# A change to a kernel

A Trainium2 kernel in raw Bass. Each change is traced through the code before it is run; then its result is given, and at the end why.

## The inputs

The reference program's inputs, by name, type and shape:

~~~text
L0_attn_u: float32 [1, 2048, 256]
L0_attn_W_in: float32 [1160, 256]
L0_attn_conv_w: float32 [640, 4]
L0_attn_conv_b: float32 [640]
L0_attn_dt_bias: float32 [8]
L0_attn_A_log: float32 [8]
L0_attn_D_param: float32 [8]
L0_attn_norm_w: float32 [512]
L0_attn_W_out: float32 [256, 512]
L0_ffn_W_q: float32 [256, 128]
L0_ffn_keys: float32 [2, 64, 64]
L0_ffn_down_embed: float32 [512, 256]
L0_ffn_up_embed: float32 [512, 256]
L0_ffn_gate_w: float32 [256, 1024]
L0_ffn_up_w: float32 [256, 1024]
L0_ffn_down_w: float32 [1024, 256]
~~~

## The kernel

This version passes the check below. Parts that the changes do not touch are left out, as marked.

~~~python
import concourse.bass as bass
from concourse import mybir
from contextlib import ExitStack
SEQ, DM, P = 2048, 256, 128
TILES = SEQ // P
GT = 4
BLOCKS = TILES // GT
BT = GT * P
AG = 2
GROUPS = TILES // AG
AT = AG * P
KD = DM // P
# ... lines 13 to 17 left out
DI, NH, HD, NS, TAPS = 512, 8, 64, 64, 4
CC = DI // P
XBC = DI + 2 * NS
CONVC = XBC // P
# ... lines 22 to 27 left out
def program(nc, A):
    fp32, bf16, f32r = mybir.dt.float32, mybir.dt.bfloat16, mybir.dt.float32r
    i32, u32 = mybir.dt.int32, mybir.dt.uint32
    HI, LO = 0, 1
# ... lines 32 to 34 left out
    with ctx:
# ... lines 36 to 43 left out
        def part(layer, *shape, split=False):
            pool = "workr" if split else "work"
            n = 1
            for d in shape:
                n *= d
            at = used.get((layer, pool), 0)
            used[layer, pool] = at + n
            assert at + n <= WORK[pool], (layer, pool, at + n)
            v = (workr if split else work)[:, at:at + n]
            names = "abcd"[:len(shape)]
            if len(shape) == 1:
                return v
            return v.rearrange(f"p ({' '.join(names)}) -> p {' '.join(names)}", **dict(zip(names, shape)))
# ... lines 57 to 67 left out
        wo = sb("wo", [P, CC, DM])
# ... lines 69 to 74 left out
        ident, tri_incl, tri_after, ones = cst[:, 0, :], cst[:, 1, :], cst[:, 2, :], cst[:, 3, :]
        after_hi = sb("after_hi", [P, P], f32r)
# ... lines 77 to 116 left out
        TTs = part("ffn", 2, BT, split=True)[0:NSEL, :, :]
# ... lines 118 to 121 left out
        coefs = part("ffn", 2, 2, BT, split=True)
        TG = part("ffn", 2, BT)
        gu = part("ffn", 2, BT)
        gus = part("ffn", 2, 2, BT, split=True)
# ... lines 126 to 132 stand in the diff
        TC = part("att", 2, AT)
        xc = part("att", 2, CC, AT)
        xB = part("att", AT)
        BTt = part("att", 2, AT)[0:NS, :, :]
        CTt = part("att", 2, AT)[0:NS, :, :]
        sp = part("att", 6, AG * NH)
        dt = part("att", 2, AG, NH)
        a = part("att", 2, AG, NH)
        decays = part("att", 2, 3, AG, NH)
        xtok = part("att", DI)
        xdt = part("att", 2, DI)
        xdd = part("att", DI)
        Btok = part("att", NS)
        Tz = part("att", 2, DI)
        CBm = part("att", P)
        y1 = part("att", 2, DI)
        ss = part("att", 2, AG)
        ygT = part("att", CC, P)
        Lx = part("att", 2, NH, P)
        obuf = part("att", AG, DM)
# ... lines 153 to 164 left out
        bank = [ctx.enter_context(nc.psum_tensor(f"bank{n}", [P, 512], fp32)) for n in range(8)]
# ... lines 166 to 192 left out
        def nth(n):
            return n + CREDIT
# ... lines 195 to 232 left out
        def split_lo(eng, unit, who, weights, done):
            for n, (name, t, by) in enumerate(weights):
                if by == who:
                    eng.wait_ge(w_hi, done + n + 1)
                    unit.tensor_tensor(flat(t, LO), stage[name], flat(t, HI).bitcast(fp32), ALU.subtract).then_inc(w_lo, 1)
        @block.sync
        def _(sync):
# ... lines 240 to 250 left out
            sync.dma_start(wo[:, :, :], A["wo"]).then_inc(in_o, 16)
# ... lines 252 to 263 left out
        def _(dve):
# ... lines 265 to 297 left out
            def normalized(i, S, xn, tiles):
                dve.wait_ge(S["hps"], nth(i * (KD if tiles == GT else 1)))
                for g in range(tiles):
                    v.tensor_scalar(xn[:, g, :], x[:, ds(i * tiles + g, 1), :].rearrange("p a d -> p (a d)"),
                                    mv[:, ds(i * tiles + g, 1), 0:1].rearrange("p a b -> p (a b)"), rstd[:, ds(i * tiles + g, 1)],
                                    ALU.subtract, ALU.mult).then_inc(S["xn"], 1)
# ... lines 304 to 308 left out
            def transposed_lo(i, S, dst):
                for k in range(KD):
                    dve.wait_ge(S["h"], nth(i * KD + (k + 1)))
# ... lines 312 to 314 left out
            def routing(i, S, part):
# ... lines 316 to 366 left out
                elif part == 5:
# ... lines 368 to 381 left out
                    v.tensor_tensor(TT[:, :, NKEY:NKEY + XKEYS], rx[:, :, 0:XKEYS],
                                    zlog[:, :].unsqueeze(2).to_broadcast([P, GT, XKEYS]), ALU.subtract).then_inc(S["tt"], 1)
# ... lines 384 to 403 left out
            def experts(i, S, c):
# ... lines 405 to 409 left out
                if c == EC - 1:
                    dve.wait_ge(S["ge"], nth(i * (EC + 1) + EC))
                    dve.wait_ge(S["rbps"], nth(i + 1))
                    v.tensor_tensor(E[:, c % 2, :], E[:, c % 2, :], bank[6][:, :], ALU.add).then_inc(S["ge"], 1)
# ... lines 414 to 416 left out
            def query_lo(i, S):
                dve.wait_ge(S["tts"], nth(i + 1))
                v.tensor_tensor(TTs[:, LO, :], bank[6][0:NSEL, :], TTs[:, HI, :].bitcast(fp32), ALU.subtract).then_inc(S["ttl"], 1)
# ... lines 420 to 423 left out
            def ffn_block(i, S, more):
# ... lines 425 to 431 left out
                for g in range(GT):
# ... lines 433 to 435 left out
                    v.scalar_tensor_tensor(x[:, t, :], bank[4 + g // 2][:, DM * (g % 2):DM * (g % 2 + 1)], 0.25, x[:, t, :],
                                           ALU.mult, ALU.add).then_inc(S["out"], 1)
# ... lines 438 to 467 left out
            v.tensor_copy(after_hi[:, :], tri_after).then_inc(prep, 1)
            v.memset(hist[:, :, :], 0.0).then_inc(prep, 1)
# ... lines 470 to 479 left out
            dve.wait_ge(ffn_s[0]["out"], nth(TILES))
            split_lo(dve, v, "v", SPLITS_A, len(SPLITS))
            dve.wait_ge(in_o, 16)
            for k in range(CC):
                v.tensor_scalar(wo[:, k, :], wo[:, k, :], normw[:, k:k + 1], None, ALU.mult).then_inc(prep, 1)
# ... lines 485 to 488 left out
            raw, ab, u1, s1, s2, pl = (sp[:, n, :] for n in range(6))
            SOFTPLUS = 5 + (SERIES - 1) + 3
# ... lines 491 to 509 left out
            def conv(f, q, p, between=None):
                c = CORDER[p]
                dst = xB[:, :] if c == CC else xc[:, q, c, :]
                dve.wait_ge(S["u"], nth(f * CONVC + (p + 1)))
                for k in range(TAPS - 2, -1, -1):
                    if k < TAPS - 2:
                        ch.wait(last)
                    w = v.scalar_tensor_tensor(dst, U[:, p % 2, k:k + AT], convw[:, c, k:k + 1], dst, ALU.mult, ALU.add)
                    if k:
                        last = ch.do(w)
                    else:
                        w.then_inc(S["conv"], 1)
                    if between:
                        between()
            def conv_silu(f, q, p):
                c = CORDER[p]
                dve.wait_ge(S["tc"], nth(f * CONVC + (p + 1)))
                if c < CC:
                    v.scalar_tensor_tensor(xc[:, q, c, :], TC[:, p % 2, :], 1.0, xc[:, q, c, :], ALU.add, ALU.mult).then_inc(S["xc"], 1)
                    return
                ch.do(v.scalar_tensor_tensor(BTt[:, q, :], TC[0:NS, p % 2, :], 1.0, xB[0:NS, :], ALU.add, ALU.mult))
                v.scalar_tensor_tensor(CTt[:, q, :], TC[NS:P, p % 2, :], 1.0, xB[NS:P, :], ALU.add, ALU.mult).then_inc(S["xc"], 1)
# ... lines 532 to 536 left out
                        if self.last is not None:
                            ch.wait(self.last)
                        self.last = self.step(self.n, *self.args)
                        self.n += 1
# ... lines 541 to 565 stand in the diff
            def gated(k, g):
                dve.wait_ge(S["ydps"], nth(k))
                dve.wait_ge(S["yoff"], nth(k))
                v.tensor_tensor(y1[:, g, :], y1[:, g, :], bank[6][:, :], ALU.add).then_inc(S["yadd"], 1)
                dve.wait_ge(S["yadd"], nth(k))
                dve.wait_ge(S["sz"], nth(k))
                v.tensor_tensor(y1[:, g, :], y1[:, g, :], Tz[:, g, :], ALU.mult).then_inc(S["yg"], 1)
            def raw_dt(f):
                dve.wait_ge(S["dtps"], nth(f + 1))
                v.tensor_tensor(raw.rearrange("p (g h) -> p g h", h=NH),
                                bank[3][:, 0:AG * NH].rearrange("p (g h) -> p g h", h=NH),
                                dtb.unsqueeze(1).to_broadcast([P, AG, NH]), ALU.add).then_inc(S["raw"], 1)
                dve.wait_ge(S["raw"], nth(f + 1))
                v.scalar_tensor_tensor(ab, raw, -1.0, raw, ALU.mult, ALU.max).then_inc(S["ab"], 1)
            def step_sizes(f, q):
                v.tensor_tensor(a[:, q, :, :], dt[:, q, :, :], negA[:, :].unsqueeze(1).to_broadcast([P, AG, NH]), ALU.mult)\
                    .then_inc(S["a"], 1)
            def step_sizes_lo(f, q):
                dve.wait_ge(S["ahi"], nth(f + 1))
                v.tensor_tensor(asplit[:, q, LO, :], a[:, q, :, :].rearrange("p g h -> p (g h)"),
                                asplit[:, q, HI, :].bitcast(fp32), ALU.subtract).then_inc(S["alo"], 1)
            def variance(step, q):
                if step == 0:
                    return ch.do(v.tensor_scalar(varc[:, 0:AG], ss[:, q, :], 0.25 / DI, RMS_EPS, ALU.mult, ALU.add))
                return rsqrt(step - 1, varc[:, 0:AG], varc[:, AG:2 * AG], 0.5)
            def residual(b, between=None):
                dve.wait_ge(S["o"], nth(b * AG + AG))
                for g in range(AG):
                    v.scalar_tensor_tensor(x[:, b * AG + g, :], obuf[:, g, :], varc[:, AG + g:AG + g + 1], x[:, b * AG + g, :],
                                           ALU.mult, ALU.add).then_inc(S["x1"], 1)
# ... lines 596 to 612 stand in the diff
                sizes = Steps(softplus, SOFTPLUS if front else 0, f, r)
                def chains():
# ... lines 615 to 655 stand in the diff
            normalized(0, S, xn_a, AG)
            lo_of(0, 0)
            raw_dt(0)
            sizes = Steps(softplus, SOFTPLUS, 0, 0)
            conv(0, 0, 0, sizes)
            conv(0, 0, 1, sizes)
            conv_silu(0, 0, 0)
            while sizes.n < sizes.count:
# ... lines 664 to 685 stand in the diff
                norm()
            ch.wait()
            residual(GROUPS - 1)
            dve.wait_ge(S["x1"], nth(TILES))
            ffn(1)
        @block.scalar
        def _(act):
            s = nc.scalar
            credit(act, "act")
            def hidden(i, S, f):
# ... lines 696 to 698 left out
                s.activation(TG[:, f % 2, :], bank[pair("F", f)][:, :], ACT.Tanh, scale=0.5).then_inc(S["tg"], 1)
            def hidden_hi(i, S, f):
# ... lines 701 to 703 left out
                s.activation(gus[:, HI, f % 2, :], gu[:, f % 2, :], ACT.Copy).then_inc(S["guh"], 1)
            def experts(i, S, c):
# ... lines 706 to 710 left out
                s.activation(TP[:, c % 2, :], bank[pair("E", c)][:, :], ACT.Tanh, scale=0.5).then_inc(S["tp"], 1)
            def experts_hi(i, S, c):
# ... lines 713 to 715 left out
                s.activation(coefs[:, HI, c % 2, :], coef[:, c % 2, :], ACT.Copy).then_inc(S["coh"], 1)
            def scores(i, S, part):
                if part == 0:
                    act.wait_ge(S["rps"], nth(i + 1))
                    act.wait_ge(S["rtps"], nth(i))
                    s.activation(rT[:, :], bank[6][:, :], ACT.Copy).then_inc(S["rT"], 1)
                elif part == 1:
                    act.wait_ge(S["rtps"], nth(i + 1))
                    act.wait_ge(S["tt"], nth(i))
                    s.activation(rtok[:, :, :].rearrange("p g k -> p (g k)"), bank[7][:, :], ACT.Copy).then_inc(S["rtok"], 1)
# ... lines 726 to 731 left out
                else:
                    act.wait_ge(S["ttps"], nth(i + 1))
                    act.wait_ge(S["rbps"], nth(i))
                    s.activation(TTs[:, HI, :], bank[6][0:NSEL, :], ACT.Copy).then_inc(S["tts"], 1)
                    act.wait_ge(S["ddps"], nth(i + 1))
                    act.wait_ge(S["dps"], nth(i * EC))
                    s.activation(DDs[:, :], bank[7][0:NSEL - 1, :], ACT.Copy).then_inc(S["dds"], 1)
# ... lines 739 to 757 left out
            def ffn(L):
                S = ffn_s[L]
                for side in range(2):
                    with act.Fori(0, BLOCKS // 2) as j:
                        i = j + side * (BLOCKS // 2)
                        for k in range(KD):
                            act.wait_ge(S["hps"], nth(i * KD + (k + 1)))
                            s.activation(hT[:, HI, k, ds(i * BT, BT)], bank[k][:, :], ACT.Copy).then_inc(S["h"], 1)
# ... lines 766 to 780 left out
            def split_hi(weights):
                for name, t, _ in weights:
                    act.wait_ge(in_w[name], 16)
                    s.activation(flat(t, HI), stage[name], ACT.Copy).then_inc(w_hi, 1)
# ... lines 785 to 788 left out
            act.wait_ge(ffn_s[0]["out"], nth(TILES))
            split_hi(SPLITS_A)
            S = att_s
            def hi_of(f, q):
                act.wait_ge(S["hps"], nth(f + 1))
                s.activation(hTb[:, q, HI, :], bank[0][:, :], ACT.Copy).then_inc(S["h"], 1)
            def conv_in(f, q, p):
                c = CORDER[p]
# ... lines 797 to 808 stand in the diff
                act.wait_ge(S["xc"], nth(f * CONVC + (p - 1)))
                s.activation(TC[:, p % 2, :], xB[:, :] if c == CC else xc[:, q, c, :], ACT.Tanh).then_inc(S["tc"], 1)
# ... lines 811 to 817 stand in the diff
                    act.wait_ge(S["ydps"], nth(k - 2))
                    s.activation(Lx[:, g, 4 * n:4 * n + 4, :].rearrange("p h l -> p (h l)"), bank[4 + n][:, :], ACT.Exp)\
                        .then_inc(S["lx"], 1)
            def tokens(k):
                act.wait_ge(S["xps"], nth(k))
                act.wait_ge(S["xdt"], nth(k - 1))
                s.activation(xtok[:, :], bank[2][:, :], ACT.Copy).then_inc(S["xt"], 1)
                act.wait_ge(S["cbm"], nth(k))
                act.wait_ge(S["stps"], nth(k - 1))
                s.activation(Btok[:, :], bank[7][:, P:P + NS], ACT.Copy).then_inc(S["bt"], 1)
            def gated_t(k):
                act.wait_ge(S["ytps"], nth(k))
                act.wait_ge(S["ss"], nth(k))
                s.activation(ygT[:, :, :].rearrange("p c t -> p (c t)"), bank[2][:, :], ACT.Copy).then_inc(S["yt"], 1)
# ... lines 832 to 838 stand in the diff
                    .then_inc(S["ss"], 1)
            def sizes(f):
                act.wait_ge(S["ab"], nth(f + 1))
                s.activation(sp[:, 2, :], sp[:, 1, :], ACT.Exp, scale=-1.0).then_inc(S["eu"], 1)
            def sizes_hi(f, q):
                act.wait_ge(S["a"], nth(f + 1))
                s.activation(asplit[:, q, HI, :], a[:, q, :, :].rearrange("p g h -> p (g h)"), ACT.Copy).then_inc(S["ahi"], 1)
            def chunk_decays(f, q):
# ... lines 847 to 914 stand in the diff
            gp = nc.gpsimd
            credit(pool, "pool")
            def lo(u, i, S):
                kind, n, j = unit(u, i)
                if kind == "F":
                    pool.wait_ge(S["guh"], nth(j * FC + (n + 1)))
                    gp.tensor_tensor(gus[:, LO, n % 2, :], gu[:, n % 2, :], gus[:, HI, n % 2, :].bitcast(fp32), ALU.subtract)\
                        .then_inc(S["gul"], 1)
                else:
                    pool.wait_ge(S["coh"], nth(j * EC + (n + 1)))
                    gp.tensor_tensor(coefs[:, LO, n % 2, :], coef[:, n % 2, :], coefs[:, HI, n % 2, :].bitcast(fp32), ALU.subtract)\
                        .then_inc(S["col"], 1)
            def coefficients(i, S, c):
# ... lines 928 to 930 left out
                gp.tensor_tensor(coef[:, c % 2, :], TP[:, c % 2, :], E[:, c % 2, :], ALU.mult).then_inc(S["coef"], 1)
# ... lines 932 to 938 left out
            def ffn(L):
                if L == 0:
                    split_lo(pool, gp, "p", SPLITS, 0)
                with pool.Fori(0, BLOCKS) as i:
# ... lines 943 to 955 stand in the diff
                gp.tensor_tensor(hb(xdt[:, g, :]), hb(xtok[:, :]), per_head(dt[:, q, g, :]), ALU.mult).then_inc(S["xdt"], 1)
                pool.wait_ge(S["xdt"], nth(k))
                pool.wait_ge(S["decays"], nth(b + 1))
                pool.wait_ge(S["stps"], nth(k - 1))
                gp.tensor_tensor(hb(xdd[:, :]), hb(xdt[:, g, :]), per_head(decays[:, q, 1, g, :]), ALU.mult).then_inc(S["xdd"], 1)
            def decayed(k, q, g):
# ... lines 962 to 989 stand in the diff
            credit(pe, "pe")
            def mm(out, pairs):
                for n, (lhsT, rhs) in enumerate(pairs):
                    last = nc.tensor.matmul(out, lhsT, rhs, start=n == 0, stop=n == len(pairs) - 1)
                return last
# ... lines 995 to 999 left out
            def split3(lhsT, rhs):
                return [(lhsT(a), rhs(b)) for a, b in ((HI, HI), (HI, LO), (LO, HI))]
            def cols(t, g):
                return t[:, P * g:P * (g + 1)]
            def ffn(L):
                S = ffn_s[L]
                with pe.Fori(0, BLOCKS) as i:
                    pe.wait_ge(S["xn"], nth(i * GT + GT))
                    for k in range(KD):
                        pe.wait_ge(S["hl"], nth(i * KD + (k - 1)))
                        transposes([(cols(bank[k], g), cols(xn[:, g, :], k)) for g in range(GT)]).then_inc(S["hps"], 1)
                    pe.wait_ge(S["hl"], nth(i * KD + KD))
# ... lines 1012 to 1027 left out
            def raw_scores(i, S):
                pe.wait_ge(S["dds"], nth(i))
                pe.wait_ge(S["ttl"], nth(i))
                mm(bank[6][:, :], [(keys[:, :], qT[:, ds(i * BT, BT)])]).then_inc(S["rps"], 1)
# ... lines 1032 to 1057 left out
            def products(u, i, S, more):
# ... lines 1059 to 1078 left out
                mm(bank[b + 1][:, :], [(sel[:, n, :], TTs[:, w, :]) for w in (HI, LO)]).then_inc(S["lps"], 1)
                if n >= 2:
                    pe.wait_ge(S["ge"], nth(j * (EC + 1) + (n - 1)))
                mm(bank[6 + n % 2][:, :], [(selb[:, n, :], DDs[:, :])]).then_inc(S["dps"], 1)
                mm(bank[b][:, :], [p for k in range(KD) for p in split3(
                    lambda q: cols(de[:, q, k, :], n), lambda q: h(q, k))]).then_inc(S["pps"], 1)
                if n == EC - 1:
                    pe.wait_ge(S["ge"], nth(j * (EC + 1) + n))
                    mm(bank[6][:, :], [(sel[:, EC, :], TTs[:, w, :]) for w in (HI, LO)]).then_inc(S["rbps"], 1)
# ... lines 1088 to 1106 left out
            pe.wait_ge(prep, 5 + CC)
            def hk(q, w, k, g=None):
                return hTb[:, q, w, AT * k:AT * (k + 1)] if g is None else hTb[:, q, w, AT * k + P * g:AT * k + P * (g + 1)]
            def transposed(f):
                pe.wait_ge(S["xn"], nth(f * AG + AG))
                pe.wait_ge(S["u"], nth(f * CONVC))
                transposes([(cols(bank[0], AG * k + g), cols(xn_a[:, g, :], k)) for k in range(KD) for g in range(AG)])\
# ... lines 1114 to 1149 stand in the diff
                transposes([(bank[7][:, P:P + NS], cols(BTt[:, q, :], g))]).then_inc(S["cbps"], 1)
            def states(k, q, g):
                pe.wait_ge(S["state"], nth(k - 1))
                pe.wait_ge(S["lx"], nth(2 * k - 1))
                mm(bank[4][:, :], [(cols(CTt[:, q, :], g), state[:, :])]).then_inc(S["offps"], 1)
                pe.wait_ge(S["lx"], nth(2 * k))
                pe.wait_ge(S["bt"], nth(k))
                pe.wait_ge(S["xdd"], nth(k))
                mm(bank[5][0:NS, :], [(Btok[:, :], xdd[:, :])]).then_inc(S["stps"], 1)
            def within(k, q, g):
                pe.wait_ge(S["m"], nth(k))
                pe.wait_ge(S["xdt"], nth(k))
                pe.wait_ge(S["yadd"], nth(k - 1))
                for c in range(CC):
                    nc.tensor.matmul(cols(bank[6], c), cols(xc[:, q, c, :], g), diagD[:, c, :],
                                     start=c == 0, stop=False, skip_group_check=True)
                for h in range(NH):
# ... lines 1167 to 1234 stand in the diff
    import concourse.bacc as bacc
    from concourse.bass_utils import run_bass_kernel_spmd
    pre = "L0_attn_"
    w = {k: np.asarray(v) for k, v in inputs.items()}
# ... lines 1239 to 1245 left out
    small = np.concatenate([
        w[pre + "conv_w"].reshape(CONVC, P, TAPS).transpose(1, 0, 2).reshape(P, CONVC * TAPS),
        w[pre + "conv_b"].reshape(CONVC, P).T, w[pre + "norm_w"].reshape(CC, P).T,
        np.broadcast_to(w[pre + "dt_bias"], (P, NH)), np.broadcast_to(w[pre + "A_log"], (P, NH)),
# ... lines 1250 to 1273 left out
~~~

## The check

Each version is built for the chip and then run in the instruction-level simulator with its race detector on. The run must end, and the outputs must be finite and agree with the reference within bounds. A version can fail by a data race, a semaphore race, a deadlock, NaN or inf, wrong values, a read of memory that it has not written, or a refusal by the build. The simulator fills memory that was never written with NaN and refuses most reads of bytes that still belong to an earlier tile.

## Change 1, to the kernel above

~~~diff
--- before.py
+++ after.py
@@ -126,7 +126,7 @@
         diagD = sb("diagD", [P, CC, P])
         hTb = part("att", 2, 2, KD * AT, split=True)
         asplit = part("att", 2, 2, AG * NH, split=True)
-        adiag = part("att", 2, NH, P, split=True)
+        adiag = part("att", 2, 2, NH * P, split=True)
         xn_a = part("att", AG, DM)
         U = part("att", 2, TAPS - 1 + AT)
         hist = sb("hist", [P, CONVC, TAPS - 1])
@@ -541,25 +541,26 @@
             def lo_of(f, q):
                 dve.wait_ge(S["h"], nth(f + 1))
                 v.tensor_tensor(hTb[:, q, LO, :], bank[0][:, :], hTb[:, q, HI, :].bitcast(fp32), ALU.subtract).then_inc(S["hl"], 1)
-            def scan_in(k, q, g):
+            def scan_in(k):
                 dve.wait_ge(S["cbps"], nth(k))
                 dve.wait_ge(S["m"], nth(k - 1))
                 v.tensor_tensor(CBm[:, :], bank[7][:, 0:P], tri_incl, ALU.mult).then_inc(S["cbm"], 1)
             def gate(k, g):
                 dve.wait_ge(S["tz"], nth(k))
-                v.scalar_tensor_tensor(Tz[:, g, :], Tz[:, g, :], 1.0, bank[3][:, :], ALU.add, ALU.mult).then_inc(S["sz"], 1)
+                v.scalar_tensor_tensor(Tz[:, g, :], Tz[:, g, :], 1.0, bank[1][:, :], ALU.add, ALU.mult).then_inc(S["sz"], 1)
             def weights_of(k, g):
                 dve.wait_ge(S["cbm"], nth(k))
                 dve.wait_ge(S["lx"], nth(2 * k))
                 v.tensor_tensor(Lx[:, g, :, :], Lx[:, g, :, :], CBm[:, :].unsqueeze(1).to_broadcast([P, NH, P]), ALU.mult)\
                     .then_inc(S["m"], 1)
-            def from_before(k, b, q, g):
+            def from_before(k, b, q, g, between):
                 dve.wait_ge(S["offps"], nth(k))
                 dve.wait_ge(S["decays"], nth(b + 1))
                 dve.wait_ge(S["ss"], nth(k - 2))
                 dve.wait_ge(S["ytps"], nth(k - 2))
                 v.tensor_tensor(hb(y1[:, g, :]), hb(bank[4][:, :]), per_head(decays[:, q, 0, g, :]), ALU.mult)\
                     .then_inc(S["yoff"], 1)
+                between()
                 dve.wait_ge(S["dec"], nth(k))
                 dve.wait_ge(S["stps"], nth(k))
                 v.tensor_tensor(state[:, :], state[:, :], bank[5][0:NS, :], ALU.add).then_inc(S["state"], 1)
@@ -596,17 +597,8 @@
                     if between:
                         between()
                 sums_of(b * AG, AG, S["x1"])
-            def first(b, q, front, prev):
+            def group(b, q, front, prev):
                 k, f, r = b * AG + 1, b + 1, 1 - q
-                weights_of(k, 0)
-                gate(k, 0)
-                from_before(k, b, q, 0)
-                if front:
-                    normalized(f, S, xn_a, AG)
-                    lo_of(f, r)
-                gated(k, 0)
-                if front:
-                    raw_dt(f)
                 if prev:
                     dve.wait_ge(S["ss"], nth(b * AG))
                 norm = Steps(variance, RSQRT + 1 if prev else 0, r)
@@ -615,41 +607,51 @@
                     for _ in range(2):
                         sizes()
                         norm()
-                if front:
+                weights_of(k, 0)
+                norm()
+                if front:
+                    normalized(f, S, xn_a, AG)
+                    norm()
+                gate(k, 0)
+                norm()
+                from_before(k, b, q, 0, norm)
+                norm()
+                if front:
+                    lo_of(f, r)
+                    norm()
+                scan_in(k + 1)
+                if front:
+                    raw_dt(f)
                     conv(f, r, 0, chains)
-                scan_in(k + 1, q, 1)
-                if front:
-                    conv(f, r, 1, chains)
-                    conv_silu(f, r, 0)
+                gated(k, 0)
                 while norm.n < norm.count:
-                    chains()
+                    norm()
                 if prev:
                     ch.wait(norm.last)
                     residual(b - 1, sizes)
-                if front:
+                weights_of(k + 1, 1)
+                sizes()
+                gate(k + 1, 1)
+                sizes()
+                from_before(k + 1, b, q, 1, sizes)
+                if front:
+                    conv(f, r, 1, chains)
                     while sizes.n < sizes.count:
                         sizes()
                     ch.wait(sizes.last)
                     step_sizes(f, r)
-            def second(b, q, front):
-                k, f, r = b * AG + 2, b + 1, 1 - q
-                if front:
-                    step_sizes_lo(f, r)
-                weights_of(k, 1)
-                gate(k, 1)
-                from_before(k, b, q, 1)
-                if front:
-                    conv_silu(f, r, 1)
+                    conv_silu(f, r, 0)
                     conv(f, r, 2)
-                gated(k, 1)
-                if front:
-                    rest_of_conv(f, r)
-                    scan_in(k + 1, r, 0)
-            def rest_of_conv(f, q):
-                conv(f, q, 3)
-                conv_silu(f, q, 2)
-                conv(f, q, 4)
-                conv_silu(f, q, 3)
+                gated(k + 1, 1)
+                if front:
+                    rest_of_front(f, r)
+                    scan_in(k + 2)
+            def rest_of_front(f, q):
+                step_sizes_lo(f, q)
+                conv_silu(f, q, 1)
+                for p in (3, 4):
+                    conv(f, q, p)
+                    conv_silu(f, q, p - 1)
                 conv_silu(f, q, 4)
             FRONT = CONVC * (TAPS - 2) + SOFTPLUS + 1
             PREV = 1 + RSQRT + 1 + AG
@@ -664,22 +666,16 @@
                 sizes()
             ch.wait(sizes.last)
             step_sizes(0, 0)
-            step_sizes_lo(0, 0)
-            conv_silu(0, 0, 1)
             conv(0, 0, 2)
-            rest_of_conv(0, 0)
-            scan_in(1, 0, 0)
-            first(0, 0, True, False)
+            rest_of_front(0, 0)
+            scan_in(1)
+            group(0, 0, True, False)
             with dve.Fori(0, GROUPS // 2 - 1) as j:
                 ch.enter(j, 2 * (FRONT + PREV))
-                second(j * 2, 0, True)
-                first(j * 2 + 1, 1, True, True)
-                second(j * 2 + 1, 1, True)
-                first(j * 2 + 2, 0, True, True)
+                group(j * 2 + 1, 1, True, True)
+                group(j * 2 + 2, 0, True, True)
                 ch.leave(GROUPS // 2 - 1)
-            second(GROUPS - 2, 0, True)
-            first(GROUPS - 1, 1, False, True)
-            second(GROUPS - 1, 1, False)
+            group(GROUPS - 1, 1, False, True)
             dve.wait_ge(S["ss"], nth(TILES))
             norm = Steps(variance, RSQRT + 1, 1)
             while norm.n < norm.count:
@@ -797,12 +793,12 @@
                 act.wait_ge(S["conv"], nth(f * CONVC + (p - 1)))
                 s.activation(U[:, p % 2, 0:TAPS - 1], hist[:, c, :], ACT.Copy).then_inc(S["hist"], 1)
                 act.wait_ge(S["pps"], nth(f * CONVC + (p + 1)))
-                s.activation(U[:, p % 2, TAPS - 1:], bank[0][:, 0:AT], ACT.Copy).then_inc(S["hist"], 1)
+                s.activation(U[:, p % 2, TAPS - 1:], bank[p % 2][:, 0:AT], ACT.Copy).then_inc(S["hist"], 1)
                 act.wait_ge(S["ydps"], nth((f - 1) * AG))
-                s.activation(xB[:, :] if c == CC else xc[:, q, c, :], bank[0][:, 0:AT], ACT.Identity,
+                s.activation(xB[:, :] if c == CC else xc[:, q, c, :], bank[p % 2][:, 0:AT], ACT.Identity,
                              bias=convb[:, c:c + 1], scale=convw[:, c, TAPS - 1:TAPS]).then_inc(S["hist"], 1)
                 act.wait_ge(S["hist"], nth(f * (3 * CONVC) + (3 * p + 1)))
-                s.activation(hist[:, c, :], bank[0][:, AT - TAPS + 1:AT], ACT.Copy).then_inc(S["u"], 1)
+                s.activation(hist[:, c, :], bank[p % 2][:, AT - TAPS + 1:AT], ACT.Copy).then_inc(S["u"], 1)
             def conv_tanh(f, q, p):
                 c = CORDER[p]
                 act.wait_ge(S["conv"], nth(f * CONVC + (p + 1)))
@@ -811,7 +807,7 @@
             def gate(k, g):
                 act.wait_ge(S["zps"], nth(k))
                 act.wait_ge(S["yg"], nth(k - 2))
-                s.activation(Tz[:, g, :], bank[3][:, :], ACT.Tanh, scale=0.5).then_inc(S["tz"], 1)
+                s.activation(Tz[:, g, :], bank[1][:, :], ACT.Tanh, scale=0.5).then_inc(S["tz"], 1)
             def exponents(k, g):
                 for n in range(2):
                     act.wait_ge(S["segps"], nth(2 * k + (n - 1)))
@@ -832,7 +828,7 @@
             def output(k, b, g):
                 act.wait_ge(S["ops"], nth(k))
                 act.wait_ge(S["x1"], nth(b * AG))
-                s.activation(obuf[:, g, :], bank[1][:, 0:DM], ACT.Copy).then_inc(S["o"], 1)
+                s.activation(obuf[:, g, :], bank[3][:, 0:DM], ACT.Copy).then_inc(S["o"], 1)
             def squares(k, q, g):
                 act.wait_ge(S["yg"], nth(k))
                 s.activation(ygT[:, :, :].rearrange("p c t -> p (c t)"), y1[:, g, :], ACT.Square, accum_out=ss[:, q, g:g + 1])\
@@ -847,68 +843,62 @@
                 act.wait_ge(S["cums"], nth(f + 1))
                 s.activation(decays[:, q, :, :, :].rearrange("p w g h -> p (w g h)"), bank[3][:, 0:3 * AG * NH], ACT.Exp)\
                     .then_inc(S["decays"], 1)
-            def first(b, q, front, prev):
+            def group(b, q, front, prev):
                 k, f, r = b * AG + 1, b + 1, 1 - q
-                if prev:
-                    gated_t(k - 1)
                 if front:
                     hi_of(f, r)
-                if prev:
-                    output(k - 1, b - 1, 1)
-                squares(k, q, 0)
+                tokens(k + 1)
                 if front:
                     sizes(f)
                     conv_in(f, r, 0)
                 gate(k + 1, 1)
-                tokens(k + 1)
                 exponents(k + 1, 1)
                 if front:
+                    conv_tanh(f, r, 0)
                     conv_in(f, r, 1)
-                    conv_tanh(f, r, 0)
-                    conv_tanh(f, r, 1)
-                    sizes_hi(f, r)
-            def second(b, q, front):
-                k, f, r = b * AG + 2, b + 1, 1 - q
-                gated_t(k - 1)
+                squares(k, q, 0)
                 if front:
                     conv_in(f, r, 2)
-                output(k - 1, b, 0)
-                if front:
-                    chunk_decays(f, r)
-                    conv_in(f, r, 3)
-                squares(k, q, 1)
-                if front:
-                    rest_of_front(f, r, k + 1)
-            def rest_of_front(f, q, k):
+                gated_t(k)
+                output(k, b, 0)
+                if front:
+                    rest_of_front(f, r)
+                squares(k + 1, q, 1)
+                if front:
+                    next_gate(f, r, k + 2)
+                gated_t(k + 1)
+                if front:
+                    exponents(k + 2, 0)
+                output(k + 1, b, 1)
+                if front:
+                    conv_tanh(f, r, 4)
+                    tokens(k + 2)
+            def rest_of_front(f, q):
+                sizes_hi(f, q)
+                conv_tanh(f, q, 1)
+                chunk_decays(f, q)
+                conv_in(f, q, 3)
+                conv_tanh(f, q, 2)
+            def next_gate(f, q, k):
+                conv_in(f, q, 4)
                 gate(k, 0)
-                conv_tanh(f, q, 2)
-                conv_in(f, q, 4)
                 conv_tanh(f, q, 3)
-                exponents(k, 0)
-                conv_tanh(f, q, 4)
-                tokens(k)
             hi_of(0, 0)
             sizes(0)
             conv_in(0, 0, 0)
             conv_in(0, 0, 1)
             conv_tanh(0, 0, 0)
-            conv_tanh(0, 0, 1)
-            sizes_hi(0, 0)
             conv_in(0, 0, 2)
-            chunk_decays(0, 0)
-            conv_in(0, 0, 3)
-            rest_of_front(0, 0, 1)
-            first(0, 0, True, False)
+            rest_of_front(0, 0)
+            next_gate(0, 0, 1)
+            exponents(1, 0)
+            conv_tanh(0, 0, 4)
+            tokens(1)
+            group(0, 0, True, False)
             with act.Fori(0, GROUPS // 2 - 1) as j:
-                second(j * 2, 0, True)
-                first(j * 2 + 1, 1, True, True)
-                second(j * 2 + 1, 1, True)
-                first(j * 2 + 2, 0, True, True)
-            second(GROUPS - 2, 0, True)
-            first(GROUPS - 1, 1, False, True)
-            second(GROUPS - 1, 1, False)
-            gated_t(TILES)
-            output(TILES, GROUPS - 1, 1)
+                group(j * 2 + 1, 1, True, True)
+                group(j * 2 + 2, 0, True, True)
+            group(GROUPS - 1, 1, False, True)
             ffn(1)
         @block.gpsimd
         def _(pool):
@@ -943,13 +933,16 @@
                     ffn_block(i, ffn_s[L])
             ffn(0)
             S = att_s
-            def scan_in(k, b, q, g):
+            def scan_in(b, q):
                 pool.wait_ge(S["alo"], nth(b + 1))
-                pool.wait_ge(S["segps"], nth(2 * (k - 1)))
-                for w in (HI, LO):
-                    m = gp.tensor_tensor(adiag[:, w, :, :], tri_incl.unsqueeze(1).to_broadcast([P, NH, P]),
-                                         asplit[:, q, w, NH * g:NH * (g + 1)].bitcast(fp32).unsqueeze(2).to_broadcast([P, NH, P]), ALU.mult)
-                m.then_inc(S["ad"], 1)
+                for g in range(AG):
+                    pool.wait_ge(S["segps"], nth(2 * (b * AG + g - 1)))
+                    for w in (HI, LO):
+                        m = gp.tensor_tensor(adiag[:, g, w, :].rearrange("p (h l) -> p h l", h=NH),
+                                             tri_incl.unsqueeze(1).to_broadcast([P, NH, P]),
+                                             asplit[:, q, w, NH * g:NH * (g + 1)].bitcast(fp32).unsqueeze(2).to_broadcast([P, NH, P]),
+                                             ALU.mult)
+                    m.then_inc(S["ad"], 1)
             def inputs(k, b, q, g):
                 pool.wait_ge(S["xt"], nth(k))
                 pool.wait_ge(S["ydps"], nth(k - 2))
@@ -962,28 +955,21 @@
                 pool.wait_ge(S["offps"], nth(k))
                 pool.wait_ge(S["state"], nth(k - 1))
                 gp.tensor_tensor(hb(state[:, :]), hb(state[:, :]), per_head(decays[0:NS, q, 2, g, :], NS), ALU.mult).then_inc(S["dec"], 1)
-            def first(b, q):
+            def group(b, q, front, prev):
                 k = b * AG + 1
                 decayed(k, q, 0)
-                scan_in(k + 1, b, q, 1)
                 inputs(k + 1, b, q, 1)
-            def second(b, q, front):
-                k = b * AG + 2
-                decayed(k, q, 1)
-                if front:
-                    scan_in(k + 1, b + 1, 1 - q, 0)
-                    inputs(k + 1, b + 1, 1 - q, 0)
-            scan_in(1, 0, 0, 0)
+                decayed(k + 1, q, 1)
+                if front:
+                    scan_in(b + 1, 1 - q)
+                    inputs(k + 2, b + 1, 1 - q, 0)
+            scan_in(0, 0)
             inputs(1, 0, 0, 0)
-            first(0, 0)
+            group(0, 0, True, False)
             with pool.Fori(0, GROUPS // 2 - 1) as j:
-                second(j * 2, 0, True)
-                first(j * 2 + 1, 1)
-                second(j * 2 + 1, 1, True)
-                first(j * 2 + 2, 0)
-            second(GROUPS - 2, 0, True)
-            first(GROUPS - 1, 1)
-            second(GROUPS - 1, 1, False)
+                group(j * 2 + 1, 1, True, True)
+                group(j * 2 + 2, 0, True, True)
+            group(GROUPS - 1, 1, False, True)
             ffn(1)
         @block.tensor
         def _(pe):
@@ -1114,36 +1100,41 @@
                     .then_inc(S["hps"], 1)
             def raw_dt(f, q):
                 pe.wait_ge(S["hl"], nth(f + 1))
-                pe.wait_ge(S["sz"], nth((f - 1) * AG + 1))
+                pe.wait_ge(S["o"], nth((f - 1) * AG))
                 for g in range(AG):
                     last = mm(bank[3][:, NH * g:NH * (g + 1)], [p for k in range(KD) for p in split3(
                         lambda w: hk(q, w, k, g), lambda w: wdt[:, w, k, :])])
                 last.then_inc(S["dtps"], 1)
             def project(f, q, p):
-                pe.wait_ge(S["u"], nth(f * CONVC + p))
-                mm(bank[0][:, 0:AT], [m for k in range(KD) for m in split3(
+                pe.wait_ge(S["u"], nth(f * CONVC + (p - 1)))
+                if p == 1:
+                    pe.wait_ge(S["sz"], nth(f * AG))
+                mm(bank[p % 2][:, 0:AT], [m for k in range(KD) for m in split3(
                     lambda w: cols(win[:, w, k, :], CORDER[p]), lambda w: hk(q, w, k))]).then_inc(S["pps"], 1)
             def sums(f, q):
                 pe.wait_ge(S["a"], nth(f + 1))
-                pe.wait_ge(S["sz"], nth(f * AG))
+                pe.wait_ge(S["o"], nth((f - 1) * AG + 1))
                 arow = a[:, q, :, :].rearrange("p g h -> p (g h)")
                 for n, w in enumerate((tri_incl, tri_after, ones)):
                     last = mm(bank[3][:, AG * NH * n:AG * NH * (n + 1)], [(w, arow)])
                 last.then_inc(S["cums"], 1)
             def gate(k, q, g):
                 pe.wait_ge(S["sz"], nth(k - 1))
-                mm(bank[3][:, :], [p for m in range(KD) for p in split3(
+                mm(bank[1][:, :], [p for m in range(KD) for p in split3(
                     lambda w: hk(q, w, m, g), lambda w: wz[:, w, m, :])]).then_inc(S["zps"], 1)
-            def decay_sums(k):
+            def decay_sums(k, g):
                 pe.wait_ge(S["ad"], nth(k))
                 pe.wait_ge(S["yoff"], nth(k - 1))
                 pe.wait_ge(S["state"], nth(k - 1))
                 for n in range(2):
-                    mm(bank[4 + n][:, :], [(after_hi[:, :], adiag[:, w, 4 * n:4 * n + 4, :].rearrange("p h l -> p (h l)"))
+                    mm(bank[4 + n][:, :], [(after_hi[:, :], adiag[:, g, w, 512 * n:512 * (n + 1)])
                                            for w in (HI, LO)]).then_inc(S["segps"], 1)
             def tokens(k, b, q, g):
                 pe.wait_ge(S["xc"], nth(b * CONVC + CONVC))
-                pe.wait_ge(S["yt"], nth(k - 2))
+                if g:
+                    pe.wait_ge(S["xt"], nth(k - 1))
+                else:
+                    pe.wait_ge(S["yt"], nth(k - 2))
                 transposes([(cols(bank[2], c), cols(xc[:, q, c, :], g)) for c in range(CC)]).then_inc(S["xps"], 1)
                 pe.wait_ge(S["bt"], nth(k - 1))
                 mm(bank[7][:, 0:P], [(cols(BTt[:, q, :], g), cols(CTt[:, q, :], g))])
@@ -1167,68 +1158,65 @@
                     last = nc.tensor.matmul(bank[6][:, HD * h:HD * (h + 1)], Lx[:, g, h, :], xdt[:, g, HD * h:HD * (h + 1)],
                                             start=False, stop=h == NH - 1, skip_group_check=True)
                 last.then_inc(S["ydps"], 1)
-            def gated_t(k, g, newest):
+            def gated_t(k, g):
                 pe.wait_ge(S["yg"], nth(k))
-                pe.wait_ge(S["xt"], nth(newest))
+                pe.wait_ge(S["xt"], nth(k + 1 - g))
+                pe.wait_ge(S["yt"], nth(k - 1))
                 transposes([(cols(bank[2], c), cols(y1[:, g, :], c)) for c in range(CC)]).then_inc(S["ytps"], 1)
             def output(k):
                 pe.wait_ge(S["yt"], nth(k))
                 pe.wait_ge(S["o"], nth(k - 1))
-                mm(bank[1][:, 0:DM], [(ygT[:, c, :], wo[:, c, :]) for c in range(CC)]).then_inc(S["ops"], 1)
-            def first(b, q, front, prev):
+                mm(bank[3][:, 0:DM], [(ygT[:, c, :], wo[:, c, :]) for c in range(CC)]).then_inc(S["ops"], 1)
+            def group(b, q, front, prev):
                 k, f, r = b * AG + 1, b + 1, 1 - q
                 states(k, q, 0)
-                if prev:
-                    gated_t(k - 1, 1, k)
                 if front:
                     transposed(f)
-                within(k, q, 0)
-                if prev:
-                    output(k - 1)
+                tokens(k + 1, b, q, 1)
                 if front:
                     raw_dt(f, r)
                     project(f, r, 0)
+                within(k, q, 0)
+                gate(k + 1, q, 1)
+                decay_sums(k + 1, 1)
+                if front:
+                    project(f, r, 1)
+                    project(f, r, 2)
+                states(k + 1, q, 1)
+                gated_t(k, 0)
+                within(k + 1, q, 1)
+                if front:
                     pe.wait_ge(S["raw"], nth(f + 1))
-                gate(k + 1, q, 1)
-                tokens(k + 1, b, q, 1)
-                decay_sums(k + 1)
-                if front:
-                    project(f, r, 1)
-            def second(b, q, front):
-                k, f, r = b * AG + 2, b + 1, 1 - q
-                states(k, q, 1)
-                gated_t(k - 1, 0, k)
-                if front:
-                    project(f, r, 2)
-                within(k, q, 1)
-                output(k - 1)
-                if front:
-                    rest_of_front(f, r, k + 1)
-            def rest_of_front(f, q, k):
+                output(k)
+                if front:
+                    rest_of_front(f, r)
+                gated_t(k + 1, 1)
+                if front:
+                    pe.wait_ge(S["decays"], nth(f + 1))
+                output(k + 1)
+                if front:
+                    decay_sums(k + 2, 0)
+                    tokens(k + 2, f, r, 0)
+            def rest_of_front(f, q):
                 sums(f, q)
                 project(f, q, 3)
-                pe.wait_ge(S["decays"], nth(f + 1))
-                gate(k, q, 0)
                 project(f, q, 4)
-                decay_sums(k)
-                tokens(k, f, q, 0)
+                pe.wait_ge(S["u"], nth(f * CONVC + 4))
+                gate(f * AG + 1, q, 0)
             transposed(0)
             raw_dt(0, 0)
             project(0, 0, 0)
             project(0, 0, 1)
             project(0, 0, 2)
-            rest_of_front(0, 0, 1)
-            first(0, 0, True, False)
+            pe.wait_ge(S["raw"], nth(1))
+            rest_of_front(0, 0)
+            decay_sums(1, 0)
+            tokens(1, 0, 0, 0)
+            group(0, 0, True, False)
             with pe.Fori(0, GROUPS // 2 - 1) as j:
-                second(j * 2, 0, True)
-                first(j * 2 + 1, 1, True, True)
-                second(j * 2 + 1, 1, True)
-                first(j * 2 + 2, 0, True, True)
-            second(GROUPS - 2, 0, True)
-            first(GROUPS - 1, 1, False, True)
-            second(GROUPS - 1, 1, False)
-            gated_t(TILES, 1, TILES)
-            output(TILES)
+                group(j * 2 + 1, 1, True, True)
+                group(j * 2 + 2, 0, True, True)
+            group(GROUPS - 1, 1, False, True)
             ffn(1)
 def kernel(**inputs):
     import numpy as np
~~~

### Trace

1. Hunks in order.
- `adiag`: from (2, NH, P) to (2, 2, NH*P), pool `workr`.
- DVE: `scan_in` loses arguments, `gate` reads bank 1, and `from_before` takes `between`. `first`/`second` become `group`, with new prologue and loop.
- ACT: `conv_in` reads bank `p % 2`, `gate` bank 1 and `output` bank 3. The group and prologue are reordered.
- Pool: `scan_in` makes both chunks of a group.
- PE: `raw_dt`, `project`, `sums`, `gate`, `tokens`, `gated_t` and `output` get new banks or waits, `decay_sums` reads a new `adiag` slice, and the group order is new.

2. Space. `adiag` grows from 2048 to 4096 elements per partition. The visible `att` sum in `workr` is hTb 2048 + asplit 2*2*16 = 64 + adiag 4096 = 6208. The visible `ffn` sum is TTs 1024 + coefs 2048 + gus 2048 = 5120, with more parts possibly in left-out lines. `assert at + n <= WORK[pool]` decides, and WORK is left out. This stays a residual risk.

3. Do the `adiag` indices fit? Pool views `adiag[:, g, w, :]` (1024) as 8 x 128. PE takes `512 * n:512 * (n + 1)`, four heads, matching bank 4+n. Reuse: chunk k'=b*2+g+1 fills slot g, last read by k'-2. The wait `segps` nth(2*(b*AG+g-1)) is 2*(k'-2), both matmul groups. At b=0, g=0 it is nth(-2). The printed `ydps` wait nth((f-1)*AG) already goes to -2 at f=0, so the threshold range is not extended.

4. Bank 0/1 alternation, CONVC=5, group b, k=2b+1, f=b+1. `transposed(f)` waits `u` nth(5f), so project 4 of f-1 is evacuated. Project 0 follows `raw_dt`, which waited `hl` nth(f+1), so both readers of hT are finished. Project 2 waits u 5f+1 (p=0 read), project 3 waits 5f+2 (p=1 read), and project 4 waits 5f+3 (p=2 read). `u` comes from the last ACT reader of each bank.

5. Bank 1 is shared with the gate. gate(k+1) waits sz(k), and sz(k) implies the gate that overwrote project 3's bank is drained. Project 1 has `sz` nth(f*AG)=k+1, so Tanh and the DVE multiply are done. gate(k+2) in `rest_of_front` is preceded by `u` nth(5f+4), closing p=3, and by sz(k+1). No two engines meet on bank 1.

6. Bank 3: raw_dt, output, sums, output. raw_dt(f) waits o nth(2b)=k-1, the last output there. output(k) follows `raw` nth(f+1). sums(f) waits o nth(2(f-1)+1)=k. output(k+1) follows `decays` nth(f+1).
 Does the prologue let raw_dt(1) overwrite sums(0) unread? Its `o` wait is only nth(0). But PE `states(1)` waits xdd(1), and Pool's `inputs` waits `decays` nth(b+1)=1 before xdd. That closes it.

7. Bank 2. tokens(k+1,1) waits xt(k). gated_t(k,0) waits xt(k+1), and gated_t(k+1,1) waits yt(k). tokens(k+2,0) waits only yt(k), although the last contents are gated_t(k+1). PE's `output(k+1)` has already waited yt(k+1). For bank 7, bt(k) implies cbm(k), because ACT waits cbm before Btok.

8. Banks 4, 5, 6. decay_sums(k+1) waits yoff(k) and state(k). states(k+1) waits lx 2k+1 for bank 4 and lx 2k+2 for bank 5. within(k+1) waits yadd(k). All hold after the move.

9. U and TC: p=4 and the next p=0 both use slot 0. conv_in(f,0) waits conv only to 5f-1. The previous group's `conv_tanh(...,4)` on ACT waited conv for p=4, so U is free. For TC, ACT `tokens` waited xps, behind PE's `xc` wait for all five, before the next conv_tanh(…,0).

10. SBUF lifetimes. xc[r]: conv_in waits ydps nth(2b)=k-1, the last reader in group b-1. hTb[r]: hi_of waits hps(f+1), issued after gate(k-1) on PE, and the skill page on TensorE says MATMULs complete in program order. ygT: output(k) on ACT waits ops(k) before squares(k+1), and output(k+1) precedes squares(k+2). obuf: `x1` nth(2b) covers residual(b-1). decays[r]: ACT passed exponents(k+1), hence state(k), dec(k) and all users in group b-1.

11. Deadlock, middle group. DVE weights(k), gate(k) and from_before(k) need offps, dec and stps of k: PE states(k) with xdd(k) from the prior group, and Pool decayed(k). lo_of(f) needs transposed(f) and hi_of, first on ACT. scan_in(k+1) needs PE tokens(k+1), placed before raw_dt. ACT tokens(k+1) then gets cbm, and sizes(f) gets ab. conv(f,0) needs conv_in 0. gated(k) needs within(k), whose m(k) exists. ACT conv_in 1 needs project 1, which needs sz(k+1). DVE reaches gate(k+1) before conv 1, with tz from ACT's earlier gate. residual(b-1) needs only o(k-1). No cycle.

12. Second half. PE states(k+1) needs project 2's u 5f+1, state(k) and xdd(k+1), where Pool has xt(k+1). DVE conv 2 needs conv_in 2, ahead of ACT gated_t(k). ACT output(k) needs x1 2b, already given. sums needs a(f+1), issued before gated(k+1). DVE step_sizes_lo needs ahi: ACT sizes_hi follows output(k). conv 3 needs conv_in 3, fed by project 3. silu 2 needs tanh 2, before ACT squares(k+1). silu 3 needs tanh 3: ACT gate(k+2) first needs u 5f+4, already passed. ACT exponents(k+2) needs PE decay_sums(k+2), after output(k+1), whose yt(k+1) was issued earlier, and ad(k+2) after alo. tokens(k+2) on PE needs silu 4, fed by tanh 4, which ACT issues before its own tokens. This drains.

13. Ends. In the last group (front False) PE does output(TILES-1) and output(TILES), and ACT does the same, so o reaches 16. DVE then waits ss(TILES), finishes norm and does residual(7). Groups: 0, loop 1..6, then 7. `q` alternates 0,1,0,…,1 correctly. Chain operations per group are unchanged in number, so `ch.enter` with 2*(FRONT+PREV) still fits two groups. `norm.last` is waited before varc is used.

14. Weighing. Every moved bank and buffer has a closing wait, and no cycle appears. The riskiest new access is project 1 into bank 1 after the gate, closed by `pe.wait_ge(S["sz"], nth(f * AG))`. The remaining doubt is the unseen WORK limit for the doubled `adiag`, along with left-out lines. The forecast is a pass.

Verdict before the run: it passes the check (chance of passing: 77 in 100).

### Result

The version passed the check.

## Why change 1 passed

A near version deadlocked:

~~~text
DeadlockException: Deadlock detected!
simulate(): machine quiescent with 31 timeline(s) still parked — deadlock:
  core 0 I-1265: parked on SemWait { wait: SyncWait { sync_type: semaphore, id: 214, ant_name: Some("a_cbps"), wait_mode: sem_ge_reg, wait_value: None, wait_reg: Some("DVE_tmp_1262") }, receive_overhead_ns: 11 }
  core 0 I-3291: parked on SemWait { wait: SyncWait { sync_type: semaphore, id: 213, ant_name: Some("a_xps"), wait_mode: sem_ge_reg, wait_value: None, wait_reg: Some("Activation_tmp_3287") }, receive_overhead_ns: 4 }
[cut]
~~~

From that version to this one (the hunks that bear on the fault; 10 others are left out):

~~~diff
--- before.py
+++ after.py
@@ -599,14 +600,4 @@
             def group(b, q, front, prev):
                 k, f, r = b * AG + 1, b + 1, 1 - q
-                weights_of(k, 0)
-                gate(k, 0)
-                from_before(k, b, q, 0)
-                if front:
-                    normalized(f, S, xn_a, AG)
-                    lo_of(f, r)
-                scan_in(k + 1)
-                gated(k, 0)
-                if front:
-                    raw_dt(f)
                 if prev:
                     dve.wait_ge(S["ss"], nth(b * AG))
@@ -840,40 +849,39 @@
                     hi_of(f, r)
                 tokens(k + 1)
-                gate(k + 1, 1)
-                if prev:
-                    gated_t(k - 1)
-                exponents(k + 1, 1)
-                if prev:
-                    output(k - 1, b - 1, 1)
-                squares(k, q, 0)
                 if front:
                     sizes(f)
                     conv_in(f, r, 0)
+                gate(k + 1, 1)
+                exponents(k + 1, 1)
+                if front:
+                    conv_tanh(f, r, 0)
                     conv_in(f, r, 1)
-                    conv_tanh(f, r, 0)
+                squares(k, q, 0)
+                if front:
+                    conv_in(f, r, 2)
                 gated_t(k)
-                if front:
-                    conv_tanh(f, r, 1)
                 output(k, b, 0)
                 if front:
-                    rest_of_front(f, r, lambda: squares(k + 1, q, 1))
-                    next_tile(f, r, k + 2)
-                else:
-                    squares(k + 1, q, 1)
-            def rest_of_front(f, q, between=None):
-                conv_in(f, q, 2)
+                    rest_of_front(f, r)
+                squares(k + 1, q, 1)
+                if front:
+                    next_gate(f, r, k + 2)
+                gated_t(k + 1)
+                if front:
+                    exponents(k + 2, 0)
+                output(k + 1, b, 1)
+                if front:
+                    conv_tanh(f, r, 4)
+                    tokens(k + 2)
+            def rest_of_front(f, q):
                 sizes_hi(f, q)
+                conv_tanh(f, q, 1)
                 chunk_decays(f, q)
                 conv_in(f, q, 3)
-                if between:
-                    between()
-            def next_tile(f, q, k):
                 conv_tanh(f, q, 2)
+            def next_gate(f, q, k):
+                conv_in(f, q, 4)
                 gate(k, 0)
-                conv_in(f, q, 4)
                 conv_tanh(f, q, 3)
-                exponents(k, 0)
-                conv_tanh(f, q, 4)
-                tokens(k)
             hi_of(0, 0)
             sizes(0)
@@ -1121,5 +1132,8 @@
             def tokens(k, b, q, g):
                 pe.wait_ge(S["xc"], nth(b * CONVC + CONVC))
-                pe.wait_ge(S["yt"], nth(k - 2))
+                if g:
+                    pe.wait_ge(S["xt"], nth(k - 1))
+                else:
+                    pe.wait_ge(S["yt"], nth(k - 2))
                 transposes([(cols(bank[2], c), cols(xc[:, q, c, :], g)) for c in range(CC)]).then_inc(S["xps"], 1)
                 pe.wait_ge(S["bt"], nth(k - 1))
@@ -1159,19 +1174,15 @@
                     transposed(f)
                 tokens(k + 1, b, q, 1)
+                if front:
+                    raw_dt(f, r)
+                    project(f, r, 0)
+                within(k, q, 0)
                 gate(k + 1, q, 1)
                 decay_sums(k + 1, 1)
-                if prev:
-                    gated_t(k - 1, 1, k + 1)
-                within(k, q, 0)
-                if prev:
-                    pe.wait_ge(S["decays"], nth(b + 1))
-                    output(k - 1)
-                if front:
-                    raw_dt(f, r)
-                    project(f, r, 0)
+                if front:
+                    project(f, r, 1)
+                    project(f, r, 2)
                 states(k + 1, q, 1)
-                if front:
-                    project(f, r, 1)
-                gated_t(k, 0, k + 1)
+                gated_t(k, 0)
                 within(k + 1, q, 1)
                 if front:
@@ -1180,18 +1191,26 @@
                 if front:
                     rest_of_front(f, r)
+                gated_t(k + 1, 1)
+                if front:
+                    pe.wait_ge(S["decays"], nth(f + 1))
+                output(k + 1)
+                if front:
+                    decay_sums(k + 2, 0)
+                    tokens(k + 2, f, r, 0)
             def rest_of_front(f, q):
-                project(f, q, 2)
                 sums(f, q)
                 project(f, q, 3)
+                project(f, q, 4)
+                pe.wait_ge(S["u"], nth(f * CONVC + 4))
                 gate(f * AG + 1, q, 0)
-                project(f, q, 4)
-                decay_sums(f * AG + 1, 0)
-                tokens(f * AG + 1, f, q, 0)
             transposed(0)
             raw_dt(0, 0)
             project(0, 0, 0)
             project(0, 0, 1)
+            project(0, 0, 2)
             pe.wait_ge(S["raw"], nth(1))
             rest_of_front(0, 0)
+            decay_sums(1, 0)
+            tokens(1, 0, 0, 0)
             group(0, 0, True, False)
             with pe.Fori(0, GROUPS // 2 - 1) as j:
~~~

The change could most easily have broken at bank 2. Chunk input transposes and gated-output transposes both use it, so the queues must take them in one order. The code's own waits decide this.

In the near version PE ran `tokens(k + 1, b, q, 1)`, whose `pe.wait_ge(S["yt"], nth(k - 2))` means yt(k-1), before `gated_t(k - 1, 1, k + 1)`. ACT ran `tokens(k + 1)`, waiting xps(k+1), before `gated_t(k - 1)`, the source of yt(k-1). At k=3, PE tokens(4) needs yt(2), while both parts of gated_t(2) stand behind tokens(4). Group 0 escapes at this point, since its `tokens(2)` needs only yt(0).

The message fits: ACT is parked on `a_xps`. DVE is parked on `a_cbps`, which the same PE function raises, likely in `scan_in(k + 1)`. The wait values are not shown, so group 1 is the likely place.

Here `gated_t(k + 1, 1)` on PE and `gated_t(k + 1)` on ACT stand in the group of their own chunk, ahead of the next group's `tokens`. PE `output(k + 1)` then waits yt(k+1) before the next input transposes. The second chunk waits `pe.wait_ge(S["xt"], nth(k - 1))`, an event ACT has already been able to reach. By the printed lines either part of the repair opens this cycle: with the new wait tokens(4) no longer needs yt(2), and with the moved calls yt(k-1) could also have been met. Neither part was run alone.

On a chip. No chip run of this version is shown, and a pass in the simulator leaves that open.

The trace in hindsight. The forecast was right. Steps 7 and 12 carry it: bank 2 alternates under xt and yt waits, and "PE's `output(k+1)` has already waited yt(k+1)" closes the next group's reuse. 

Step 11 ends "No cycle" without stating that the previous group's gated transposes now precede tokens(k+1) on both PE and ACT. That is the exact order the near version broke, so it was closed only indirectly. Recounted, k=3 now needs xt(3), which ACT gives at the end of group 0.

Step 2 rested on the left-out `WORK`. The pass settles that 6208 visible elements fit with whatever else is there. Step 13's claim about chain counts rested partly on unprinted chain code, and the pass shows that it held in this run.

To carry over. When a bank serves two kinds of work and the issue order on several in-order queues is changed, take the first group that has a predecessor and check that every awaited event is produced by a call standing ahead of the waits that depend on it, on each queue.
